# A change to a kernel

A Trainium2 kernel in raw Bass. Each change is traced through the code before it is run; then its result is given, and at the end why.

## The inputs

From the reference program:

~~~python
kernel_name = 'mk_macaron_d1_jaxref_r8_6b26a0'
_drawn_inputs = setup_inputs
def setup_inputs(seed: int=0):
    np.random.seed(seed)
    _w = jnp.asarray
    def _L0_attn_setup():
        import jax, jax.numpy as jnp
        import numpy as np
        HEADS = 8
        BLOCK = 32
        key = jax.random.key(seed)
        ks = jax.random.split(key, 4)
        b, n, d, f = (4, 512, 128, 128)
        x = jax.random.normal(ks[0], (b, n, d), dtype=jnp.float32)
        w_qkv = jax.random.normal(ks[1], (3 * d, d), dtype=jnp.float32) * d ** (-0.5)
        w_out = jax.random.normal(ks[2], (d, d), dtype=jnp.float32) * d ** (-0.5)
        b_out = jnp.zeros((d,), dtype=jnp.float32)
        proj = jax.random.normal(ks[3], (HEADS, d // HEADS, f), dtype=jnp.float32) * (d // HEADS) ** (-0.5)
        return {'x': x, 'w_qkv': w_qkv, 'w_out': w_out, 'b_out': b_out, 'proj': proj}
    _L0_attn_in = _L0_attn_setup()
    def _L0_ffn_setup():
        import jax, jax.numpy as jnp
        import numpy as np
        HIDDEN = 128
        INTER = 512
        key = jax.random.key(seed)
        k1, k2, k3, k4, k5 = jax.random.split(key, 5)
        hidden_states = jax.random.normal(k1, (4, 256, HIDDEN), dtype=jnp.float32)
        W1 = jax.random.normal(k2, (HIDDEN, INTER), dtype=jnp.float32) * (1.0 / np.sqrt(HIDDEN))
        b1 = jax.random.normal(k3, (INTER,), dtype=jnp.float32) * 0.02
        W2 = jax.random.normal(k4, (INTER, HIDDEN), dtype=jnp.float32) * (1.0 / np.sqrt(INTER))
        b2 = jax.random.normal(k5, (HIDDEN,), dtype=jnp.float32) * 0.02
        return {'hidden_states': hidden_states, 'W1': W1, 'b1': b1, 'W2': W2, 'b2': b2}
    _L0_ffn_in = _L0_ffn_setup()
    _d = {'L0_attn_x': _L0_attn_in['x'], 'L0_attn_w_qkv': _L0_attn_in['w_qkv'], 'L0_attn_w_out': _L0_attn_in['w_out'], 'L0_attn_b_out': _L0_attn_in['b_out'], 'L0_attn_proj': _L0_attn_in['proj'], 'L0_ffn_W1': _L0_ffn_in['W1'], 'L0_ffn_b1': _L0_ffn_in['b1'], 'L0_ffn_W2': _L0_ffn_in['W2'], 'L0_ffn_b2': _L0_ffn_in['b2']}
    _x0 = _d['L0_attn_x']
    _d['L0_attn_x'] = jax.random.normal(jax.random.fold_in(jax.random.key(seed), 1), (4, 512, 128), dtype=_x0.dtype)
    del _x0
    return _d
def setup_inputs(seed=0):
    import zlib
    import numpy as np
    out = dict(_drawn_inputs(seed))
    spreads = {'L0_attn_b_out': (0.0, 0.1)}
    factors = {'L0_attn_proj': 4.806, 'L0_ffn_b1': 5.173, 'L0_ffn_b2': 3.11}
    for name, (base, spread) in spreads.items():
        noise = np.random.default_rng([zlib.crc32(name.encode()), seed]).standard_normal(out[name].shape)
        drawn = base * np.exp(spread * noise) if base else spread * noise
        out[name] = jnp.asarray(drawn.astype(out[name].dtype))
    for name, factor in factors.items():
        out[name] = (out[name] * factor).astype(out[name].dtype)
    return out
~~~

## The kernel

This version passes the check below. Parts that the changes do not touch are left out, as marked.

~~~python
from contextlib import ExitStack
import concourse.bass as bass
from concourse import mybir
F32 = mybir.dt.float32
F32R = mybir.dt.float32r
ALU = mybir.AluOpType
ACT = mybir.ActivationFunctionType
P = 128
D = 128
INTER = 512
NI = INTER // P
HEADS = 8
HD = D // HEADS
F = 128
BLOCK = 32
CHUNK = 512
NT = CHUNK // P
NB = P // BLOCK
VW = HD + 1
ROWS = 4 * HD
GROUP = 2
NG = HEADS // GROUP
# ... lines 23 to 25 left out
def macaron_kernel(nc, x, w_qkv, w_out, b_out, proj, W1, b1, W2, b2, out):
    B, N, _ = x.shape
    NC = B * N // CHUNK
    x_chunks = x.rearrange("b n d -> (b n) d").rearrange("(c t p) d -> c p t d", p=P, t=NT)
    out_chunks = out.rearrange("b n d -> (b n) d").rearrange("(c t p) d -> c p t d", p=P, t=NT)
    with ExitStack() as ctx:
        def sb(name, shape, dt=F32):
            return ctx.enter_context(nc.sbuf_tensor(name, shape, dt))
        def sem(name):
            return ctx.enter_context(nc.semaphore(name))
        w1 = sb("w1", [P, INTER])
        w1_hi = sb("w1_hi", [P, INTER], F32R)
        w1_lo = sb("w1_lo", [P, INTER], F32R)
        w2 = sb("w2", [P, NI, D])
# ... lines 40 to 44 left out
        wout_rows = sb("wout_rows", [P, D])
        woutT = sb("woutT", [P, D])
        proj_rows = sb("proj_rows", [ROWS, HEADS, F])
        proj_round = sb("proj_round", [ROWS, HEADS, F], F32R)
        proj_packed = sb("proj_packed", [ROWS + 1, HEADS, F], F32R)
        bias_rows = sb("bias_rows", [NI + 1, D])
        bias_cols = sb("bias_cols", [P, NI + 1])
        bout_bc = sb("bout_bc", [P, D])
# ... lines 53 to 62 stand in the diff
        gap_sq = [sb(f"gap_sq{k}", [P, NT]) for k in range(3)]
        both = [sb(f"both{k}", [P, NT, 2]) for k in range(3)]
        spread = [sb(f"spread{k}", [P, NT]) for k in range(3)]
        mean = [sb(f"mean{k}", [P, NT]) for k in range(3)]
        var_eps = [sb(f"var_eps{k}", [P, NT]) for k in range(3)]
        rstd = [sb(f"rstd{k}", [P, NT]) for k in range(3)]
        xn = [sb(f"xn{k}", [P, NT, D]) for k in range(3)]
        xnT_hi = [sb(f"xnT_hi{k}", [P, CHUNK], F32R) for k in range(3)]
        xnT_lo = [sb(f"xnT_lo{k}", [P, CHUNK], F32R) for k in range(3)]
        hidden = [sb(f"hidden{k}", [P, NI, CHUNK]) for k in range(2)]
# ... lines 73 to 75 left out
        qk_packed = sb("qk_packed", [ROWS + 1, 2, HEADS, CHUNK], F32R)
        expo = sb("expo", [P, 2, 2, CHUNK])
        feat = sb("feat", [P, FEAT_BUFS, 2, CHUNK])
        scores_sb = sb("scores_sb", [P, 2, GROUP, NT, BLOCK])
        v_blocks = sb("v_blocks", [P, NT, HEADS, NB, VW])
        z = sb("z", [P, 2, HEADS // 2, NB])
        z_inv = sb("z_inv", [P, 2, HEADS // 2, NB])
# ... lines 83 to 92 stand in the diff
        w_act = sem("w_act")
        consts = sem("consts")
        w_turned = sem("w_turned")
        w_split = sem("w_split")
        turned = [sem(f"turned{k}") for k in range(3)]
        hidden_sum = [sem(f"hidden_sum{k}") for k in range(2)]
        y_sum = [sem(f"y_sum{k}") for k in range(2)]
        y_turned = [sem(f"y_turned{k}") for k in range(2)]
# ... lines 101 to 108 left out
        scores_out = sem("scores_out")
        xn_hi = [sem(f"xn_hi{k}") for k in range(3)]
        hidden_ready = [sem(f"hidden_ready{k}") for k in range(2)]
        y_ready = [sem(f"y_ready{k}") for k in range(2)]
        qk_hi_ready = sem("qk_hi_ready")
        v_ready = sem("v_ready")
        attnT_ready = sem("attnT_ready")
        stat_part = [sem(f"stat_part{k}") for k in range(3)]
        xn_ready = [sem(f"xn_ready{k}") for k in range(3)]
        xn_lo = [sem(f"xn_lo{k}") for k in range(3)]
        feat_ready = sem("feat_ready")
        z_part = sem("z_part")
        attn_ready = sem("attn_ready")
        x1_ready = sem("x1_ready")
        x2_ready = sem("x2_ready")
        x3_ready = sem("x3_ready")
# ... lines 125 to 145 stand in the diff
                    for r in (0, 2 * HD):
                        sp.dma_start(qk_packed[r:r + HD, s, :, :].bitcast(F32),
                                     qk_hi[:, s, :].bitcast(F32)).then_inc(qk_moved, 16)
                wait(sp, qk_lo_ready, c + 1)
                for s in range(2):
                    for r in (HD, 3 * HD):
                        sp.dma_start(qk_packed[r:r + HD, s, :, :].bitcast(F32),
                                     qk_lo[:, s, :].bitcast(F32)).then_inc(qk_moved, 16)
# ... lines 154 to 169 stand in the diff
            sp.wait_ge(stored, 16 * NC)
        @block.tensor
        def _(pe):
            def turn_normed(k, c, bank):
                for t in range(NT):
                    wait(pe, xn_ready[k], NT * c + t + 1)
                    mm = pe.transpose(bank[:, t * P:(t + 1) * P], xn[k][:, t, :], ident[:, :])
                mm.then_inc(turned[k], 1)
            def split_product(bank, w_hi, w_lo, k, tokens=slice(0, CHUNK)):
# ... lines 179 to 193 stand in the diff
                    mm = pe.transpose(bank[:, t * P:(t + 1) * P], yT[k][:, t * P:(t + 1) * P], ident[:, :])
                mm.then_inc(y_turned[k], 1)
            def qk_product(c):
                wait(pe, xn_hi[1], c + 1)
                wait(pe, xn_lo[1], c + 1)
                for s in range(2):
                    mm = split_product(wide[0][:, s, :], wqk_hi[:, s, :], wqk_lo[:, s, :], 1)
                mm.then_inc(qk_sum, 1)
            def v_product(c):
                for t in range(NT):
                    bank, tokens = wide[1][:, 0, t * D:(t + 1) * D], slice(t * P, (t + 1) * P)
                    pe.matmul(bank, xnT_hi[1][:, tokens], wv_hi[:, :], start=True, stop=False)
                    pe.matmul(bank, xnT_hi[1][:, tokens], wv_lo[:, :], start=False, stop=False)
                    mm = pe.matmul(bank, xnT_lo[1][:, tokens], wv_hi[:, :], start=False, stop=True)
                mm.then_inc(v_sum, 1)
            def feature_product(c, h):
                for s in range(2):
                    mm = pe.matmul(wide[h % 2][:, s, :], proj_packed[:, h, :], qk_packed[:, s, h, :],
                                   start=True, stop=True)
                mm.then_inc(t_sum, 1)
# ... lines 214 to 224 stand in the diff
            def mix(c, g):
                wait(pe, scores_out, NG * c + g + 1)
                for hh in range(GROUP):
# ... lines 228 to 234 stand in the diff
                mm.then_inc(mixed, 1)
            def turn_attn(c, bank):
                wait(pe, attn_ready, 2 * c + 2)
                for j in range(NB):
                    mm = pe.transpose(bank[:, j * P:(j + 1) * P],
                                      attn[:, j, :, :].rearrange("p h d -> p (h d)"), ident[:, :])
                mm.then_inc(attn_turned, 1)
            def out_product(c, bank):
                wait(pe, attnT_ready, c + 1)
                for t in range(NT):
                    mm = pe.matmul(bank[:, t * D:(t + 1) * D],
# ... lines 246 to 371 stand in the diff
                wait(act, turned[k], c + 1)
                nc.scalar.copy(xnT_hi[k][:, :], bank).then_inc(xn_hi[k], 1)
            def relu(k, c, i, bank):
                wait(act, hidden_sum[k], NI * c + i + 1)
                nc.scalar.activation(hidden[k][:, i, :], bank, ACT.Relu,
                                     bias=bias_cols[:, i:i + 1]).then_inc(hidden_ready[k], 1)
            def y_out(k, c, bank):
                wait(act, y_sum[k], c + 1)
                nc.scalar.activation(yT[k][:, :], bank, ACT.Identity, bias=bias_cols[:, NI:NI + 1],
                                     scale=0.5).then_inc(y_ready[k], 1)
            def exp(c, h):
                wait(act, t_sum, HEADS * c + h + 1)
                wait(act, feat_ready, HEADS * c + h - 1)
                nc.scalar.activation(expo[:, h % 2, :, :], wide[h % 2][:, :, :], ACT.Exp,
                                     bias=minus_one[:, 0:1]).then_inc(exp_done, 1)
            def scores_copy(c, g):
# ... lines 388 to 394 stand in the diff
                nc.scalar.copy(qk_hi[:, :, :], wide[0][:, :, :]).then_inc(qk_hi_ready, 1)
            def v_copy(c):
                wait(act, v_sum, c + 1)
                wait(act, mixed, NG * c)
                for j in range(NB):
# ... lines 400 to 468 stand in the diff
                base = 4 * c
                for t in range(NT):
                    bn = nc.vector.bn_stats(stats[k][:, t, :], src[:, t, :])
                bn.then_inc(stat_part[k], 1)
                even, odd = stats[k][:, :, 0:3], stats[k][:, :, 3:6]
# ... lines 474 to 479 left out
                nc.vector.tensor_scalar(spread[k][:, :], both[k][:, :, 1], 1.0 / D, EPS, ALU.mult, ALU.add).then_inc(stat_part[k], 1)
# ... lines 481 to 483 left out
            def norm_apply(k, c, src):
                wait(dve, rstd_ready[k], c + 1)
                for t in range(NT):
                    nc.vector.tensor_scalar(xn[k][:, t, :], src[:, t, :], mean[k][:, t:t + 1],
                                            rstd[k][:, t:t + 1], ALU.subtract, ALU.mult).then_inc(xn_ready[k], 1)
            def normed_lo(k, c, bank):
                wait(dve, xn_hi[k], c + 1)
                nc.vector.tensor_tensor(xnT_lo[k][:, :], bank, xnT_hi[k][:, :].bitcast(F32),
                                        ALU.subtract).then_inc(xn_lo[k], 1)
            def feature(c, h):
                wait(dve, exp_done, HEADS * c + h + 1)
                wait(dve, scored, HEADS * c + h + 1 - FEAT_BUFS if h >= FEAT_BUFS else HEADS * c)
                nc.vector.scalar_tensor_tensor(
                    out=feat[:, h % FEAT_BUFS, :, :], in0=expo[:, h % 2, :, :], scalar=1.0,
# ... lines 498 to 504 stand in the diff
                wait(dve, z_part, 4 * c + 2 * half + 1)
                nc.vector.reciprocal(z_inv[:, half, :, :], z[:, half, :, :]).then_inc(z_part, 1)
                wait(dve, z_part, 4 * c + 2 * half + 2)
                wait(dve, attn_turned, c)
                nc.vector.tensor_tensor(
                    attn[:, :, n * half:n * (half + 1), :].rearrange("p j h d -> p h j d"),
# ... lines 511 to 577 stand in the diff
                nc.vector.tensor_copy(wqk_hi[:, s, :].rearrange("p (d h) -> p d h", h=HEADS),
                                      turned_w[:, s, :].rearrange("p (h d) -> p d h", h=HEADS)).then_inc(w_split, 1)
            nc.vector.tensor_copy(wv_hi[:, :], turned_w[:, 2, :]).then_inc(w_split, 1)
            dve.wait_ge(w_split, 5)
            for s in range(2):
                nc.vector.tensor_tensor(wqk_lo[:, s, :].rearrange("p (d h) -> p d h", h=HEADS),
                                        turned_w[:, s, :].rearrange("p (h d) -> p d h", h=HEADS),
                                        wqk_hi[:, s, :].rearrange("p (d h) -> p d h", h=HEADS).bitcast(F32),
                                        ALU.subtract).then_inc(w_split, 1)
            nc.vector.tensor_tensor(wv_lo[:, :], turned_w[:, 2, :], wv_hi[:, :].bitcast(F32),
                                    ALU.subtract).then_inc(w_split, 1)
            nc.vector.tensor_copy(woutT[:, :], turned_w[:, 3, :]).then_inc(w_split, 1)
            dve.wait_ge(w_loaded[W_PROJ], 16 * 4)
            nc.vector.tensor_copy(proj_round[:, :, :], proj_rows[:, :, :]).then_inc(w_split, 1)
            nc.vector.tensor_copy(proj_packed[0:2 * HD, :, :], proj_rows[0:2 * HD, :, :]).then_inc(w_split, 1)
# ... lines 593 to 613 stand in the diff
                wait(pool, stat_part[k], 4 * (c + 1))
                nc.gpsimd.tensor_tensor(rstd[k][:, :], var_eps[k][:, :], minus_half[:, :], ALU.pow).then_inc(rstd_ready[k], 1)
            def add_bout(c):
                wait(pool, x1_ready, c + 1)
                wait(pool, x2_ready, c)
# ... lines 619 to 631 stand in the diff
            pool.wait_ge(pool_set, 2)
# ... lines 633 to 648 stand in the diff
    import numpy as _np
    import concourse.bacc as _bacc
    from concourse import mybir as _mybir
    from concourse.bass_utils import run_bass_kernel_spmd as _run
    nc = _bacc.Bacc("TRN2", target_bir_lowering=False, num_devices=1)
# ... lines 654 to 663 left out
~~~

## The check

Each version is built for the chip and then run in the instruction-level simulator with its race detector on. The run must end, and the outputs must be finite and agree with the reference within bounds. A version can fail by a data race, a semaphore race, a deadlock, NaN or inf, wrong values, a read of memory that it has not written, or a refusal by the build. The simulator fills memory that was never written with NaN and refuses most reads of bytes that still belong to an earlier tile. The race detector takes semaphore waits and drains, with what follows from them, as order. Queue order serves between TensorE's matmuls and transposes, except in the row-tile case below; on another engine it does not order a compute instruction's write after an earlier compute instruction's read, whatever the distance. It also counts as data races, when nothing orders them, two engines on one PSUM bank and 32-partition quadrant, reads included; two matmuls from different row tiles of one tiling mode into one bank and quadrant; and two Pool instructions in which different Q7 cores both read or both write the same 16 partitions, the cores being counted from each operand's start partition. A wait on an engine's compute instruction covers its earlier compute instructions. Most reads of SBUF or PSUM bytes last written under another tensor's name are refused, padding included.

## Change 1, to the kernel above

~~~diff
--- before.py
+++ after.py
@@ -53,10 +53,11 @@
         ident = sb("ident", [P, P])
         minus_half = sb("minus_half", [P, NT])
         minus_one = sb("minus_one", [P, 1])
-        x_in = sb("x_in", [P, NT, D])
+        x_in = sb("x_in", [P, NC, NT, D])
         x1 = sb("x1", [P, NT, D])
         x1_bout = sb("x1_bout", [P, NT, D])
         x2 = sb("x2", [P, NT, D])
+        x2_kept = sb("x2_kept", [P, NT, D])
         x3 = sb("x3", [P, NT, D])
         stats = [sb(f"stats{k}", [P, NT, 6]) for k in range(3)]
         gap = [sb(f"gap{k}", [P, NT]) for k in range(3)]
@@ -83,10 +84,12 @@
         attn = sb("attn", [P, NB, HEADS, HD])
         attnT = sb("attnT", [P, NT, NB, BLOCK])
         wide = [ctx.enter_context(nc.psum_tensor(f"wide{i}", [P, 2, CHUNK], F32)) for i in range(2)]
-        S = [ctx.enter_context(nc.psum_tensor(f"S{i}", [P, CHUNK], F32))[:, :] for i in range(2)]
-        O = ctx.enter_context(nc.psum_tensor("O", [P, 2, CHUNK], F32))
+        S = ctx.enter_context(nc.psum_tensor("S", [P, CHUNK], F32))[:, :]
+        O = ctx.enter_context(nc.psum_tensor("O", [P, CHUNK], F32))[:, :]
+        X = [ctx.enter_context(nc.psum_tensor(f"X{i}", [P, CHUNK], F32))[:, :] for i in range(2)]
         w_loaded = [sem(f"w_loaded{i}") for i in range(7)]
-        x_loaded = sem("x_loaded")
+        x_first = sem("x_first")
+        x_rest = sem("x_rest")
         qk_moved = sem("qk_moved")
         stored = sem("stored")
         pool_set = sem("pool_set")
@@ -125,21 +128,19 @@
         qk_lo_ready = sem("qk_lo_ready")
         rstd_ready = [sem(f"rstd_ready{k}") for k in range(3)]
         x1_bout_ready = sem("x1_bout_ready")
+        x2_kept_ready = sem("x2_kept_ready")
         W_W1, W_QKV, W_BIAS, W_W2, W_PROJ, W_OUT, W_BOUT = range(7)
         def wait(eng, semaphore, count):
             if not isinstance(count, int) or count > 0:
                 eng.wait_ge(semaphore, count)
         block = ctx.enter_context(nc.Block())
         def schedule(eng, step):
-            step(0, True, None)
+            step(0, ffn_a=False, prepare=True, ffn_b=False)
             with eng.Fori(1, NC - 1) as c:
-                step(c, True, True)
-            step(NC - 1, None, True)
+                step(c, ffn_a=True, prepare=True, ffn_b=True)
+            step(NC - 1, ffn_a=False, prepare=False, ffn_b=True)
         @block.sync
         def _(sp):
-            def load_x(c):
-                wait(sp, x1_ready, c)
-                sp.dma_start(x_in[:, :, :], x_chunks[c]).then_inc(x_loaded, 16)
             def move_qk(c):
                 wait(sp, qk_hi_ready, c + 1)
                 for s in range(2):
@@ -154,16 +155,17 @@
             def store(c):
                 wait(sp, x3_ready, c + 1)
                 sp.dma_start(out_chunks[c], x3[:, :, :]).then_inc(stored, 16)
-            def step(c, ffn_a, ffn_b):
-                if ffn_a is not None:
-                    load_x(c + 1)
+            def step(c, ffn_a, prepare, ffn_b):
+                if prepare:
                     move_qk(c + 1)
-                if ffn_b is not None:
+                if ffn_b:
                     store(c - 1)
-            load_x(0)
+            sp.dma_start(x_in[:, 0, :, :], x_chunks[0]).then_inc(x_first, 16)
             sp.dma_start(w1[:, :], W1).then_inc(w_loaded[W_W1], 16)
             sp.dma_start(wqkv_rows[:, :, :], w_qkv.rearrange("(s r) d -> r s d", s=3)).then_inc(w_loaded[W_QKV], 16)
             sp.dma_start(w2[:, :, :], W2.rearrange("(i p) d -> p i d", p=P)).then_inc(w_loaded[W_W2], 16)
+            for c in range(1, NC):
+                sp.dma_start(x_in[:, c, :, :], x_chunks[c]).then_inc(x_rest, 16)
             move_qk(0)
             schedule(sp, step)
             store(NC - 1)
@@ -179,15 +181,14 @@
                 pe.matmul(bank, w_hi, xnT_hi[k][:, tokens], start=True, stop=False)
                 pe.matmul(bank, w_lo, xnT_hi[k][:, tokens], start=False, stop=False)
                 return pe.matmul(bank, w_hi, xnT_lo[k][:, tokens], start=False, stop=True)
-            def ffn_up(k, half, pair):
-                for i in range(2):
-                    cols = slice((2 * half + i) * P, (2 * half + i + 1) * P)
-                    split_product(pair[:, i, :], w1_hi[:, cols], w1_lo[:, cols], 2 * k).then_inc(hidden_sum[k], 1)
-            def ffn_down(k, c, bank):
-                for i in range(NI):
-                    wait(pe, hidden_ready[k], NI * c + i + 1)
-                    mm = pe.matmul(bank, w2[:, i, :], hidden[k][:, i, :], start=(i == 0), stop=(i == NI - 1))
-                mm.then_inc(y_sum[k], 1)
+            def ffn_up(k, i, bank):
+                cols = slice(i * P, (i + 1) * P)
+                split_product(bank, w1_hi[:, cols], w1_lo[:, cols], 2 * k).then_inc(hidden_sum[k], 1)
+            def ffn_down(k, c, i, bank):
+                wait(pe, hidden_ready[k], NI * c + i + 1)
+                mm = pe.matmul(bank, w2[:, i, :], hidden[k][:, i, :], start=(i == 0), stop=(i == NI - 1))
+                if i == NI - 1:
+                    mm.then_inc(y_sum[k], 1)
             def turn_y(k, c, bank):
                 wait(pe, y_ready[k], c + 1)
                 for t in range(NT):
@@ -214,11 +215,13 @@
             def score(c, h):
                 g = h // GROUP
                 wait(pe, feat_ready, HEADS * c + h + 1)
+                if h and h % GROUP == 0:
+                    wait(pe, scores_out, NG * c + h // GROUP)
                 for t in range(NT):
                     for j in range(NB):
                         tok = slice(t * P + j * BLOCK, t * P + (j + 1) * BLOCK)
                         col = ((h % GROUP) * NT + t) * BLOCK
-                        mm = pe.matmul(S[g % 2][j * BLOCK:(j + 1) * BLOCK, col:col + BLOCK],
+                        mm = pe.matmul(S[j * BLOCK:(j + 1) * BLOCK, col:col + BLOCK],
                                        feat[:, h % FEAT_BUFS, 1, tok], feat[:, h % FEAT_BUFS, 0, tok],
                                        start=True, stop=True)
                 mm.then_inc(scored, 1)
@@ -228,7 +231,7 @@
                     h = g * GROUP + hh
                     col = (h % (HEADS // 2)) * NB * VW
                     for t in range(NT):
-                        mm = pe.matmul(O[t * BLOCK:(t + 1) * BLOCK, h // (HEADS // 2), col:col + NB * VW],
+                        mm = pe.matmul(O[t * BLOCK:(t + 1) * BLOCK, col:col + NB * VW],
                                        scores_sb[:, g % 2, hh, t, :],
                                        v_blocks[:, t, h, :, :].rearrange("p j w -> p (j w)"),
                                        start=True, stop=True)
@@ -246,126 +249,130 @@
                                    attnT[:, t, :, :].rearrange("p j q -> p (j q)"), woutT[:, :],
                                    start=True, stop=True)
                 mm.then_inc(out_sum, 1)
-            def step(c, ffn_a, ffn_b):
-                O0, O1 = O[:, 0, :], O[:, 1, :]
+            def ffn_a_early(c):
+                wait(pe, xn_lo[0], c + 1)
+                for i in range(NI):
+                    if i >= 2:
+                        wait(pe, hidden_ready[0], NI * c + i - 1)
+                    ffn_up(0, i, X[i % 2])
+                wait(pe, hidden_ready[0], NI * c + 3)
+                for i in range(NI):
+                    ffn_down(0, c, i, X[0])
+                turn_y(0, c, X[1])
+            def step(c, ffn_a, prepare, ffn_b):
                 wait(pe, qk_moved, 8 * 16 * (c + 1))
-                wait(pe, qk_lo_ready, c + 1)
                 feature_product(c, 0)
+                if ffn_b:
+                    turn_normed(2, c - 1, X[0])
                 wait(pe, v_ready, NB * (c + 1))
                 feature_product(c, 1)
-                wait(pe, x2_ready, c)
+                if ffn_a:
+                    turn_normed(0, c + 1, X[1])
                 score(c, 0)
                 wait(pe, feat_ready, HEADS * c + 1)
                 feature_product(c, 2)
+                if ffn_a:
+                    wait(pe, xn_lo[2], c)
+                    wait(pe, xn_lo[0], c + 2)
+                    ffn_up(0, 0, X[0])
+                    ffn_up(0, 1, X[1])
                 score(c, 1)
-                if ffn_b is not None:
-                    turn_normed(2, c - 1, O1)
                 wait(pe, feat_ready, HEADS * c + 2)
                 feature_product(c, 3)
-                wait(pe, attnT_ready, c)
+                if ffn_a:
+                    wait(pe, hidden_ready[0], NI * (c + 1) + 1)
+                    ffn_up(0, 2, X[0])
+                    wait(pe, hidden_ready[0], NI * (c + 1) + 2)
+                    ffn_up(0, 3, X[1])
                 score(c, 2)
-                if ffn_a is not None:
-                    wait(pe, xn_lo[2], c)
-                    turn_normed(0, c + 1, O1)
+                wait(pe, x2_ready, c)
+                mix(c, 0)
                 wait(pe, feat_ready, HEADS * c + 3)
                 feature_product(c, 4)
+                if ffn_a:
+                    wait(pe, hidden_ready[0], NI * (c + 1) + 3)
+                    ffn_down(0, c + 1, 0, X[0])
+                    ffn_down(0, c + 1, 1, X[0])
                 score(c, 3)
-                if ffn_a is not None:
-                    wait(pe, xn_lo[0], c + 2)
-                    wait(pe, feat_ready, HEADS * c + 4)
-                    ffn_up(0, 0, wide[1])
-                mix(c, 0)
-                if ffn_a is not None:
-                    wait(pe, feat_ready, HEADS * c + 5)
-                    ffn_up(0, 1, wide[0])
-                    wait(pe, hidden_ready[0], NI * (c + 1) + 2)
-                else:
-                    wait(pe, feat_ready, HEADS * c + 4)
+                wait(pe, feat_ready, HEADS * c + 4)
                 feature_product(c, 5)
-                wait(pe, scores_out, NG * c + 1)
+                if ffn_a:
+                    ffn_down(0, c + 1, 2, X[0])
+                    ffn_down(0, c + 1, 3, X[0])
                 score(c, 4)
-                if ffn_a is not None:
-                    wait(pe, hidden_ready[0], NI * (c + 1) + 4)
-                else:
-                    wait(pe, feat_ready, HEADS * c + 5)
+                mix(c, 1)
+                wait(pe, feat_ready, HEADS * c + 5)
                 feature_product(c, 6)
+                if ffn_a:
+                    turn_y(0, c + 1, X[1])
                 score(c, 5)
-                if ffn_a is not None:
-                    ffn_down(0, c + 1, O1)
-                mix(c, 1)
+                if ffn_b:
+                    wait(pe, xn_lo[2], c)
+                    ffn_up(1, 0, X[0])
                 wait(pe, feat_ready, HEADS * c + 6)
                 feature_product(c, 7)
-                wait(pe, scores_out, NG * c + 2)
                 score(c, 6)
-                if ffn_a is not None:
-                    turn_y(0, c + 1, O1)
+                wait(pe, attn_ready, 2 * c + 1)
+                mix(c, 2)
+                if ffn_b:
+                    if ffn_a:
+                        wait(pe, x1_ready, c + 2)
+                    ffn_up(1, 1, X[1])
                 score(c, 7)
-                if ffn_a is not None:
-                    wait(pe, x1_ready, c + 2)
-                else:
-                    wait(pe, xn_lo[2], c)
-                mix(c, 2)
-                if ffn_b is not None:
-                    wait(pe, xn_lo[2], c)
+                if ffn_b:
+                    wait(pe, hidden_ready[1], NI * (c - 1) + 1)
+                    ffn_up(1, 2, X[0])
+                    wait(pe, hidden_ready[1], NI * (c - 1) + 2)
+                    ffn_up(1, 3, X[1])
+                mix(c, 3)
+                if prepare:
+                    if ffn_b:
+                        wait(pe, hidden_ready[1], NI * (c - 1) + 3)
+                    turn_normed(1, c + 1, X[0])
                     wait(pe, feat_ready, HEADS * c + 7)
-                    ffn_up(1, 0, wide[0])
+                    qk_product(c + 1)
+                if ffn_b:
+                    wait(pe, hidden_ready[1], NI * c)
+                turn_attn(c, X[1])
+                if prepare:
                     wait(pe, feat_ready, HEADS * c + 8)
-                    ffn_up(1, 1, wide[1])
-                mix(c, 3)
-                if ffn_a is not None:
-                    wait(pe, scores_out, NG * c + 3)
-                    turn_normed(1, c + 1, S[0])
-                    if ffn_b is not None:
-                        wait(pe, hidden_ready[1], NI * (c - 1) + 2)
-                    else:
-                        wait(pe, feat_ready, HEADS * c + 7)
-                    qk_product(c + 1)
-                wait(pe, scores_out, NG * c + 4)
-                turn_attn(c, S[1])
-                if ffn_b is not None:
-                    ffn_down(1, c - 1, O1)
-                out_product(c, O0)
-                if ffn_a is not None:
-                    if ffn_b is not None:
-                        wait(pe, hidden_ready[1], NI * c)
-                    else:
-                        wait(pe, feat_ready, HEADS * c + 8)
                     v_product(c + 1)
-                if ffn_b is not None:
-                    wait(pe, xn_lo[1], c + 2 if ffn_a is not None else c + 1)
-                    wait(pe, scores_out, NG * c + 3)
-                    turn_y(1, c - 1, S[0])
+                out_product(c, O)
+                if ffn_b:
+                    for i in range(NI):
+                        ffn_down(1, c - 1, i, X[0])
+                    turn_y(1, c - 1, X[1])
             pe.wait_ge(consts, 1)
-            turn_normed(0, 0, O[:, 1, :])
             pe.wait_ge(w_loaded[W_BIAS], 32)
-            pe.transpose(S[0][:, 0:NI + 1], bias_rows[:, :], ident[0:NI + 1, 0:NI + 1]).then_inc(w_turned, 1)
+            pe.transpose(S[:, 0:NI + 1], bias_rows[:, :], ident[0:NI + 1, 0:NI + 1]).then_inc(w_turned, 1)
+            turn_normed(0, 0, X[1])
             pe.wait_ge(w_loaded[W_QKV], 16)
             for s in range(3):
                 pe.transpose(wide[1][:, 0, s * D:(s + 1) * D], wqkv_rows[:, s, :], ident[:, :])
             pe.wait_ge(w_loaded[W_OUT], 16)
             pe.transpose(wide[1][:, 0, 3 * D:4 * D], wout_rows[:, :], ident[:, :]).then_inc(w_turned, 1)
             pe.wait_ge(w_split, 2)
-            pe.wait_ge(xn_lo[0], 1)
-            ffn_up(0, 0, wide[0])
+            pe.wait_ge(w_loaded[W_W2], 16)
+            ffn_a_early(0)
+            turn_normed(1, 0, X[0])
             pe.wait_ge(w_split, 9)
-            ffn_up(0, 1, wide[1])
-            pe.wait_ge(w_loaded[W_W2], 16)
-            ffn_down(0, 0, O[:, 1, :])
-            turn_y(0, 0, O[:, 0, :])
-            turn_normed(1, 0, S[0])
             qk_product(0)
             v_product(0)
-            pe.wait_ge(w_split, 14)
-            pe.wait_ge(consts, 6)
+            pe.wait_ge(x1_ready, 1)
+            turn_normed(0, 1, X[1])
+            ffn_a_early(1)
+            pe.wait_ge(w_split, 12)
+            pe.wait_ge(consts, 7)
             schedule(pe, step)
-            pe.wait_ge(y_ready[1], NC - 1)
-            turn_normed(2, NC - 1, O[:, 1, :])
+            turn_normed(2, NC - 1, X[0])
             pe.wait_ge(xn_lo[2], NC)
-            ffn_up(1, 0, wide[0])
-            ffn_up(1, 1, wide[1])
-            pe.wait_ge(x2_ready, NC)
-            ffn_down(1, NC - 1, O[:, 0, :])
-            turn_y(1, NC - 1, O[:, 1, :])
+            ffn_up(1, 0, wide[0][:, 0, :])
+            ffn_up(1, 1, wide[0][:, 1, :])
+            ffn_up(1, 2, wide[1][:, 0, :])
+            ffn_up(1, 3, wide[1][:, 1, :])
+            for i in range(NI):
+                ffn_down(1, NC - 1, i, X[0])
+            turn_y(1, NC - 1, O)
         @block.scalar
         def _(act):
             def normed_hi(k, c, bank):
@@ -388,7 +395,7 @@
                 wait(act, scored, HEADS * c + GROUP * (g + 1))
                 wait(act, mixed, NG * c + g - 1)
                 nc.scalar.copy(scores_sb[:, g % 2, :, :, :].rearrange("p h t q -> p (h t q)"),
-                               S[g % 2][:, 0:GROUP * NT * BLOCK]).then_inc(scores_out, 1)
+                               S[:, 0:GROUP * NT * BLOCK]).then_inc(scores_out, 1)
             def qk_copy(c):
                 wait(act, qk_sum, c + 1)
                 wait(act, qk_moved, 8 * 16 * c)
@@ -400,69 +407,78 @@
                     rows = slice(j * BLOCK, (j + 1) * BLOCK)
                     nc.scalar.copy(v_blocks[rows, :, :, j, 0:HD].rearrange("p t h d -> p (t h) d"),
                                    wide[1][rows, 0, :].rearrange("p (th d) -> p th d", d=HD)).then_inc(v_ready, 1)
-            def step(c, ffn_a, ffn_b):
-                exp(c, 0)
-                exp(c, 1)
-                exp(c, 2)
-                scores_copy(c, 0)
-                if ffn_b is not None:
-                    normed_hi(2, c - 1, O[:, 1, :])
-                exp(c, 3)
-                if ffn_a is not None:
-                    normed_hi(0, c + 1, O[:, 1, :])
-                exp(c, 4)
-                scores_copy(c, 1)
-                if ffn_a is not None:
-                    relu(0, c + 1, 0, wide[1][:, 0, :])
-                    relu(0, c + 1, 1, wide[1][:, 1, :])
-                    relu(0, c + 1, 2, wide[0][:, 0, :])
-                    relu(0, c + 1, 3, wide[0][:, 1, :])
-                exp(c, 5)
-                exp(c, 6)
-                scores_copy(c, 2)
-                if ffn_a is not None:
-                    y_out(0, c + 1, O[:, 1, :])
-                exp(c, 7)
-                scores_copy(c, 3)
-                if ffn_b is not None:
-                    relu(1, c - 1, 0, wide[0][:, 0, :])
-                    relu(1, c - 1, 1, wide[0][:, 1, :])
-                    relu(1, c - 1, 2, wide[1][:, 0, :])
-                    relu(1, c - 1, 3, wide[1][:, 1, :])
-                if ffn_a is not None:
-                    normed_hi(1, c + 1, S[0][:, :])
-                    qk_copy(c + 1)
+            def attn_copy(c):
                 wait(act, attn_turned, c + 1)
                 wait(act, out_sum, c)
                 nc.scalar.copy(attnT[:, :, :, :].rearrange("p t j q -> p j t q"),
-                               S[1][:, :].rearrange("p (j t q) -> p j t q", j=NB, t=NT)).then_inc(attnT_ready, 1)
-                if ffn_b is not None:
-                    y_out(1, c - 1, O[:, 1, :])
-                if ffn_a is not None:
+                               X[1].rearrange("p (j t q) -> p j t q", j=NB, t=NT)).then_inc(attnT_ready, 1)
+            def step(c, ffn_a, prepare, ffn_b):
+                exp(c, 0)
+                if ffn_b:
+                    normed_hi(2, c - 1, X[0])
+                exp(c, 1)
+                if ffn_a:
+                    normed_hi(0, c + 1, X[1])
+                exp(c, 2)
+                if ffn_a:
+                    relu(0, c + 1, 0, X[0])
+                    relu(0, c + 1, 1, X[1])
+                scores_copy(c, 0)
+                exp(c, 3)
+                if ffn_a:
+                    relu(0, c + 1, 2, X[0])
+                    relu(0, c + 1, 3, X[1])
+                exp(c, 4)
+                scores_copy(c, 1)
+                exp(c, 5)
+                if ffn_a:
+                    y_out(0, c + 1, X[0])
+                exp(c, 6)
+                scores_copy(c, 2)
+                if ffn_b:
+                    relu(1, c - 1, 0, X[0])
+                exp(c, 7)
+                if ffn_b:
+                    relu(1, c - 1, 1, X[1])
+                scores_copy(c, 3)
+                if ffn_b:
+                    relu(1, c - 1, 2, X[0])
+                    relu(1, c - 1, 3, X[1])
+                if prepare:
+                    normed_hi(1, c + 1, X[0])
+                    qk_copy(c + 1)
+                attn_copy(c)
+                if prepare:
                     v_copy(c + 1)
+                if ffn_b:
+                    y_out(1, c - 1, X[0])
             act.dma_start(bias_rows[0:NI, :], b1.rearrange("(i p) -> i p", p=P)).then_inc(w_loaded[W_BIAS], 16)
             act.dma_start(bias_rows[NI:NI + 1, :], b2.rearrange("(a d) -> a d", a=1)).then_inc(w_loaded[W_BIAS], 16)
             act.dma_start(wout_rows[:, :], w_out).then_inc(w_loaded[W_OUT], 16)
             for r in range(0, ROWS, HD):
                 act.dma_start(proj_rows[r:r + HD, :, :], proj.rearrange("h d f -> d h f")).then_inc(w_loaded[W_PROJ], 16)
             act.dma_start(bout_bc[:, :], b_out.rearrange("(a d) -> a d", a=1).broadcast_to([P, D])).then_inc(w_loaded[W_BOUT], 16)
-            normed_hi(0, 0, O[:, 1, :])
             act.wait_ge(w_turned, 1)
-            nc.scalar.copy(bias_cols[:, 0:NI], S[0][:, 0:NI])
-            nc.scalar.mul(bias_cols[:, NI:NI + 1], S[0][:, NI:NI + 1], 0.5).then_inc(w_act, 1)
+            nc.scalar.copy(bias_cols[:, 0:NI], S[:, 0:NI])
+            nc.scalar.mul(bias_cols[:, NI:NI + 1], S[:, NI:NI + 1], 0.5).then_inc(w_act, 1)
+            normed_hi(0, 0, X[1])
             act.wait_ge(w_act, 1)
             for i in range(NI):
-                relu(0, 0, i, wide[i // 2][:, i % 2, :])
-            y_out(0, 0, O[:, 1, :])
-            normed_hi(1, 0, S[0][:, :])
+                relu(0, 0, i, X[i % 2])
+            y_out(0, 0, X[0])
+            normed_hi(1, 0, X[0])
             qk_copy(0)
-            act.wait_ge(consts, 6)
+            act.wait_ge(consts, 7)
             v_copy(0)
+            normed_hi(0, 1, X[1])
+            for i in range(NI):
+                relu(0, 1, i, X[i % 2])
+            y_out(0, 1, X[0])
             schedule(act, step)
-            normed_hi(2, NC - 1, O[:, 1, :])
+            normed_hi(2, NC - 1, X[0])
             for i in range(NI):
                 relu(1, NC - 1, i, wide[i // 2][:, i % 2, :])
-            y_out(1, NC - 1, O[:, 0, :])
+            y_out(1, NC - 1, X[0])
         @block.vector
         def _(dve):
             def norm_stats(k, c, src):
@@ -498,7 +514,7 @@
                     in1=wide[h % 2][:, :, :], op0=ALU.min, op1=ALU.max).then_inc(feat_ready, 1)
             def divide(c, half):
                 n = HEADS // 2
-                sums = O[:, half, 0:n * NB * VW].rearrange("p (h j w) -> p h j w", h=n, j=NB)
+                sums = O[:, 0:n * NB * VW].rearrange("p (h j w) -> p h j w", h=n, j=NB)
                 wait(dve, mixed, NG * c + 2 * (half + 1))
                 nc.vector.tensor_scalar(z[:, half, :, :], sums[:, :, :, HD], Z_EPS, None,
                                         ALU.add).then_inc(z_part, 1)
@@ -511,67 +527,66 @@
                     sums[:, :, :, 0:HD],
                     z_inv[:, half, :, :].rearrange("p h (j a) -> p h j a", a=1).broadcast_to([P, n, NB, HD]),
                     ALU.mult).then_inc(attn_ready, 1)
-            def step(c, ffn_a, ffn_b):
-                O0, O1 = O[:, 0, :], O[:, 1, :]
+            def step(c, ffn_a, prepare, ffn_b):
+                if ffn_b:
+                    norm_apply(2, c - 1, x2)
+                if ffn_a:
+                    norm_stats(0, c + 1, x_in[:, c + 1, :, :])
                 feature(c, 0)
-                if ffn_b is not None:
-                    norm_apply(2, c - 1, x2)
+                if ffn_b:
+                    normed_lo(2, c - 1, X[0])
+                if ffn_a:
+                    norm_apply(0, c + 1, x_in[:, c + 1, :, :])
                 feature(c, 1)
-                if ffn_a is not None:
-                    wait(dve, x_loaded, 16 * (c + 2))
-                    norm_stats(0, c + 1, x_in)
-                feature(c, 2)
-                if ffn_a is not None:
-                    norm_apply(0, c + 1, x_in)
-                if ffn_b is not None:
-                    normed_lo(2, c - 1, O1)
-                feature(c, 3)
-                if ffn_a is not None:
-                    normed_lo(0, c + 1, O1)
-                feature(c, 4)
-                feature(c, 5)
+                if ffn_a:
+                    normed_lo(0, c + 1, X[1])
+                for h in range(2, 6):
+                    feature(c, h)
+                divide(c, 0)
                 feature(c, 6)
-                divide(c, 0)
+                if ffn_a:
+                    ffn_a_residual(c + 1)
+                    norm_stats(1, c + 1, x1)
                 feature(c, 7)
-                if ffn_a is not None:
-                    wait(dve, y_turned[0], c + 2)
-                    wait(dve, x1_bout_ready, c + 1)
-                    add_residual(x1, x_in, O1, x1_ready)
-                    wait(dve, x1_ready, c + 2)
-                    norm_stats(1, c + 1, x1)
+                if prepare:
                     norm_apply(1, c + 1, x1)
                 divide(c, 1)
-                if ffn_a is not None:
-                    normed_lo(1, c + 1, S[0][:, :])
+                if prepare:
+                    normed_lo(1, c + 1, X[0])
                     qk_lo_part(c + 1)
                 wait(dve, out_sum, c + 1)
                 wait(dve, x1_bout_ready, c + 1)
-                if ffn_b is not None:
-                    wait(dve, y_turned[1], c)
-                    if ffn_a is None:
-                        wait(dve, stored, 16 * (c - 1))
-                    add_residual(x3, x2, S[0], x3_ready)
-                wait(dve, x3_ready, c)
-                add_residual(x2, x1_bout, O0, x2_ready)
+                if ffn_b:
+                    wait(dve, x2_kept_ready, c)
+                add_residual(x2, x1_bout, O, x2_ready)
                 wait(dve, x2_ready, c + 1)
                 norm_stats(2, c, x2)
+                if ffn_b:
+                    wait(dve, y_turned[1], c)
+                    if not prepare:
+                        wait(dve, stored, 16 * (c - 1))
+                    add_residual(x3, x2_kept, X[1], x3_ready)
+            def ffn_a_residual(c):
+                wait(dve, y_turned[0], c + 1)
+                wait(dve, x1_bout_ready, c)
+                add_residual(x1, x_in[:, c, :, :], X[1], x1_ready)
+                wait(dve, x1_ready, c + 1)
             def add_residual(dst, src, bank, ready):
-                nc.vector.tensor_tensor(dst[:, :, :].rearrange("p t d -> p (t d)"),
-                                        src[:, :, :].rearrange("p t d -> p (t d)"), bank,
+                nc.vector.tensor_tensor(dst[:, :, :], src[:, :, :], bank.rearrange("p (t d) -> p t d", d=D),
                                         ALU.add).then_inc(ready, 1)
             def qk_lo_part(c):
                 wait(dve, qk_hi_ready, c + 1)
                 wait(dve, qk_moved, 8 * 16 * c)
                 nc.vector.tensor_tensor(qk_lo[:, :, :], wide[0][:, :, :], qk_hi[:, :, :].bitcast(F32),
                                         ALU.subtract).then_inc(qk_lo_ready, 1)
-            dve.wait_ge(x_loaded, 16)
-            norm_stats(0, 0, x_in)
+            dve.wait_ge(x_first, 16)
+            norm_stats(0, 0, x_in[:, 0, :, :])
             dve.wait_ge(w_loaded[W_W1], 16)
             nc.vector.tensor_copy(w1_hi[:, :], w1[:, :]).then_inc(w_split, 1)
             dve.wait_ge(w_split, 1)
             nc.vector.tensor_tensor(w1_lo[:, :], w1[:, :], w1_hi[:, :].bitcast(F32), ALU.subtract).then_inc(w_split, 1)
-            norm_apply(0, 0, x_in)
-            normed_lo(0, 0, O[:, 1, :])
+            norm_apply(0, 0, x_in[:, 0, :, :])
+            normed_lo(0, 0, X[1])
             dve.wait_ge(w_turned, 2)
             turned_w = wide[1][:, 0, :].rearrange("p (s c) -> p s c", c=D)
             for s in range(2):
@@ -593,21 +608,24 @@
             dve.wait_ge(w_split, 10)
             nc.vector.tensor_tensor(proj_packed[2 * HD:ROWS, :, :], proj_rows[2 * HD:ROWS, :, :],
                                     proj_round[2 * HD:ROWS, :, :].bitcast(F32), ALU.subtract).then_inc(w_split, 1)
-            nc.vector.memset(proj_packed[ROWS:ROWS + 1, :, :].bitcast(F32), 1.0).then_inc(w_split, 1)
-            nc.vector.memset(qk_packed[ROWS:ROWS + 1, :, :, :].bitcast(F32), 1.0).then_inc(w_split, 1)
-            dve.wait_ge(y_turned[0], 1)
-            add_residual(x1, x_in, O[:, 0, :], x1_ready)
-            dve.wait_ge(x1_ready, 1)
+            dve.wait_ge(x_rest, 16 * (NC - 1))
+            norm_stats(0, 1, x_in[:, 1, :, :])
+            ffn_a_residual(0)
             norm_stats(1, 0, x1)
+            norm_apply(0, 1, x_in[:, 1, :, :])
             norm_apply(1, 0, x1)
-            normed_lo(1, 0, S[0][:, :])
+            normed_lo(1, 0, X[0])
             qk_lo_part(0)
+            normed_lo(0, 1, X[1])
+            ffn_a_residual(1)
+            norm_stats(1, 1, x1)
             schedule(dve, step)
             norm_apply(2, NC - 1, x2)
-            normed_lo(2, NC - 1, O[:, 1, :])
+            normed_lo(2, NC - 1, X[0])
             dve.wait_ge(y_turned[1], NC)
+            dve.wait_ge(x2_kept_ready, NC)
             dve.wait_ge(stored, 16 * (NC - 1))
-            add_residual(x3, x2, O[:, 1, :], x3_ready)
+            add_residual(x3, x2_kept, O, x3_ready)
         @block.gpsimd
         def _(pool):
             def reciprocal_root(k, c):
@@ -619,13 +637,19 @@
                 nc.gpsimd.tensor_tensor(x1_bout[:, :, :], x1[:, :, :],
                                         bout_bc[:, :].rearrange("p (a d) -> p a d", a=1).broadcast_to([P, NT, D]),
                                         ALU.add).then_inc(x1_bout_ready, 1)
-            def step(c, ffn_a, ffn_b):
-                if ffn_a is not None:
+            def keep_x2(c):
+                nc.gpsimd.tensor_copy(x2_kept[:, :, :], x2[:, :, :]).then_inc(x2_kept_ready, 1)
+            def step(c, ffn_a, prepare, ffn_b):
+                if ffn_a:
                     reciprocal_root(0, c + 1)
+                if ffn_b:
+                    keep_x2(c - 1)
+                if ffn_a:
                     reciprocal_root(1, c + 1)
+                reciprocal_root(2, c)
+                if prepare:
                     add_bout(c + 1)
-                reciprocal_root(2, c)
-                if ffn_b is not None:
+                if ffn_b:
                     wait(pool, stored, 16 * c)
             nc.gpsimd.memset(minus_half[:, :], -0.5).then_inc(pool_set, 1)
             nc.gpsimd.memset(ident[:, :], 0.0).then_inc(pool_set, 1)
@@ -633,16 +657,23 @@
             nc.gpsimd.affine_select(out=ident[:, :], in_=ident[:, :], compare_op=ALU.not_equal, fill=1.0,
                                     base=0, pattern=[[-1, P]], channel_multiplier=1).then_inc(consts, 1)
             reciprocal_root(0, 0)
-            nc.gpsimd.memset(minus_one[:, :], -1.0)
+            nc.gpsimd.memset(minus_one[:, :], -1.0).then_inc(pool_set, 1)
+            pool.wait_ge(pool_set, 3)
+            nc.gpsimd.memset(proj_packed[ROWS:ROWS + 1, :, :].bitcast(F32), 1.0)
+            nc.gpsimd.memset(qk_packed[ROWS:ROWS + 1, :, :, :].bitcast(F32), 1.0).then_inc(consts, 1)
+            pool.wait_ge(consts, 2)
             nc.gpsimd.memset(v_blocks[:, :, :, :, :], 0.0).then_inc(consts, 1)
-            pool.wait_ge(consts, 2)
+            pool.wait_ge(consts, 3)
             for j in range(NB):
                 nc.gpsimd.memset(v_blocks[j * BLOCK:(j + 1) * BLOCK, :, :, j, HD:VW], 1.0).then_inc(consts, 1)
-                pool.wait_ge(consts, 3 + j)
+                pool.wait_ge(consts, 4 + j)
             pool.wait_ge(w_loaded[W_BOUT], 16)
+            reciprocal_root(0, 1)
             reciprocal_root(1, 0)
             add_bout(0)
+            reciprocal_root(1, 1)
             schedule(pool, step)
+            keep_x2(NC - 1)
 _INS = ['L0_attn_x', 'L0_attn_w_qkv', 'L0_attn_w_out', 'L0_attn_b_out', 'L0_attn_proj',
         'L0_ffn_W1', 'L0_ffn_b1', 'L0_ffn_W2', 'L0_ffn_b2']
 def kernel(**inputs):
~~~

### Trace

1. The diff, in order.
   - SBUF: x_in grows to [P, NC, NT, D] and x2_kept is new.
   - PSUM: one S bank, one O bank, and X[0] and X[1]. x_loaded splits into x_first and x_rest, and x2_kept_ready is new.
   - schedule: three flags. The SP queue loads every chunk up front.
   - PE: ffn_up and ffn_down go one bank at a time; score gains a scores_out wait; mix uses one O bank; prologue, step and tail are rewritten.
   - ACT and DVE: same order of ideas, on X. x3 now adds x2_kept.
   - Pool: keep_x2, the ones-row memsets, and consts now counts to 7.

2. Sizes. NC = 4*512/512 = 4, so step 0, Fori with c = 1 and 2, then step 3. PSUM is wide 2*2, S 1, O 1, X 2, which is 8 banks. SBUF grows by 6 + 2 KiB per partition. The new add_residual views `bank` as (t d), which matches [P, NT, D].

3. Loads. `x_rest` receives 3 DMAs and the only wait is 16*3 = 48, the full count. `x_first` has one DMA and a wait at 16. No partial count is used.

4. Pool constants. pool_set reaches 3 with minus_one. The memset on row 64 starts at another partition, so its core numbering differs from that of the full-height memsets; `pool.wait_ge(pool_set, 3)` stands before it and `consts` 2 after it. consts runs ident 1, rows 2, v_blocks 3, ones 4 to 7, against waits of 3 and `4 + j`. PE and ACT both wait for 7. The Trainium skill's GPSIMD page says consecutive Pool instructions are no barrier between cores; these waits supply it. w_split is now 2 + 3 + 3 + 1 + 3 = 12, the new PE wait.

5. Prologue banks. X[1] takes turn_normed(0,0); ffn_a_early(0) waits xn_lo[0] >= 1. X[0] is rewritten by up 2 after hidden_ready 1, by down after 3; X[1] by up 3 after 2, by turn_y after y_ready, which follows relu 3. turn_normed(1,0,X[0]) follows y_ready. turn_normed(0,1,X[1]) follows `x1_ready, 1`. ffn_a_early(1) on X[0] follows xn_lo[1] >= 1 inside qk_product. v_product over turned_w follows w_split 9.

6. Can the prologue cycle? DVE runs stats(0,1), residual(0), stats(1,0), apply(0,1), apply(1,0). Pool answers with root(0,1), root(1,0), add_bout(0), root(1,1). ACT waits consts 7, which needs only Pool's own instructions and stat_part[0] = 4. residual(1) waits y_turned[0] 2 and x1_bout_ready 1, both produced by then. The overwrite of x1 follows add_bout(0) by that wait and apply(1,0) through xn_ready[1], turned[1] and the later turn_y. No cycle.

7. Removed PE wait on qk_lo_ready: does feature_product overwrite wide[0] under qk_lo_part? `qk_moved, 8*16*(c+1)` needs all eight DMAs, four of them issued after qk_lo_ready. It is implied.

8. S with one bank. score(c,2) waits scores_out 4c+1, h = 4 waits 4c+2, h = 6 waits 4c+3. h = 0 follows mix(c-1,3), which waited 4c. scores_copy(0) needs scored 8c+2, and score(1) is issued before score(2). No conflict, no cycle.

9. O with one bank. Heads 4 to 7 reuse columns 0 to 271. mix(c,2) follows `attn_ready, 2*c+1`, the last read in divide(c,0). divide(c,0) starts at mixed 4c+2, and mix(c,2) is the next PE write to O. out_product follows attnT_ready, hence attn_ready 2c+2. mix(c+1,0) follows `x2_ready`.

10. Middle trip c = 1 on X.
   - X[0]: turn_normed(2,0), released by xn_lo[2] >= 1; up 0; up 2 after hidden 9; down after 11; y_out read before turn_y; up(1,0); up(1,2) after hidden_ready[1] 1; turn_normed(1,2) after 3; down(1) after qk_product's xn_lo[1].
   - X[1]: turn_normed(0,2), up 1, up 3, turn_y, up(1,1) after x1_ready 3, up(1,3) after 2, turn_attn after 4, turn_y(1) after attnT_ready.
   At c = 2, turn_normed(0,3,X[1]) meets the x3 read of step 1: it waits xn_ready[0] from norm_apply(0,3), later on DVE than that read. Closed.

11. Cycle test at c = 1. PE turn_y(0) needs ACT exp 5 then y_out; exp 5 needs product 5 and feature 3, issued before. DVE divide(c,0) stands after feature 5 and needs mix(c,1), which comes before PE waits for feature 5. score 6 needs feature 6, after divide(c,0). up(1,1) needs residual after feature 6, while feature 7 needs exp 7, which needs relu(1,0), already fed by up(1,0). mix 3 needs scores_copy 3 after relu 1. attn_copy precedes v_copy as turn_attn precedes v_product on PE. It all advances.

12. keep_x2(c-1) has no wait of its own. Is x2 ready? The preceding root(2,c-1) waits stat_part[2] >= 4c, posted by DVE after norm_stats, which waited x2_ready c. The next write of x2 waits x2_kept_ready c; DVE's own readers were passed through rstd_ready and xn_hi. Does it overwrite x2_kept under the x3 read? Pool ends step c with `wait(pool, stored, 16*c)`, after x3 chunk c-1. Safe, the tail keep_x2(3) included.

13. x3 in step 2 rewrites x3 with no stored wait of its own. norm_apply(0,3) on DVE needs rstd_ready[0] 4, from Pool root(0,3), issued after Pool waited stored >= 16. At c = 3 the wait is 32, in the tail 48. All ordered.

14. Tail and last trip. c = 3 has no ffn_a: X[1] was freed by x3 of step 2, before feature(3,0) on DVE. turn_normed(2,3,X[0]) follows y_ready[1]. wide is free after feat_ready 32 in score 7. O is free because xn_ready[2] comes after the x2 add. The last ffn_down accumulates unbroken in X[0].

15. Accumulation: the step interleaves ffn_down 0,1 and 2,3 with scores and feature products, but none of these touches X[0], so no first_mm clears its bits.

16. Weighing. One operand rests on the builder: `x_in[:, c + 1, :, :]` with a loop register, element aligned and at most chunk 3. The riskiest ordering is the x3 rewrite, closed by Pool's `wait(pool, stored, 16 * c)` through rstd_ready[0]. No fault was found, so the forecast is a pass.

Verdict before the run: it passes the check (chance of passing: 88 in 100).

### Result

The version passed the check.

## Why change 1 passed

A near version failed with a data race:

~~~text
RaceCondition: Serialization hazard (Pool instruction with Q7 core 4 writing SBUF partitions 64-79 then Pool instruction with Q7 core 0 writing SBUF partitions 64-79): the earlier instruction is Pool instruction #10 and engine Pool is only synchronized with Pool instructions through #6 when the current instruction issues; two Q7 cores both reading, or both writing, the same 16 SBUF partitions at the same time can corrupt data and hang the Pool engine (seen on trn2 hardware). Make the Pool engine wait for the earlier instruction's completion before it issues the current one.
Earlier instruction:
[cut]
~~~

From that version to this one:

~~~diff
--- before.py
+++ after.py
@@ -362,5 +362,5 @@
             turn_normed(0, 1, X[1])
             ffn_a_early(1)
-            pe.wait_ge(w_split, 13)
+            pe.wait_ge(w_split, 12)
             pe.wait_ge(consts, 7)
             schedule(pe, step)
@@ -658,5 +658,6 @@
                                     base=0, pattern=[[-1, P]], channel_multiplier=1).then_inc(consts, 1)
             reciprocal_root(0, 0)
-            nc.gpsimd.memset(minus_one[:, :], -1.0)
+            nc.gpsimd.memset(minus_one[:, :], -1.0).then_inc(pool_set, 1)
+            pool.wait_ge(pool_set, 3)
             nc.gpsimd.memset(proj_packed[ROWS:ROWS + 1, :, :].bitcast(F32), 1.0)
             nc.gpsimd.memset(qk_packed[ROWS:ROWS + 1, :, :, :].bitcast(F32), 1.0).then_inc(consts, 1)
~~~

The change moves the ones-row memsets from the Vector engine to Pool, and that is where it could most easily have broken. ROWS = 4 * 16 = 64, so `proj_packed[ROWS:ROWS + 1, :, :]` starts at partition 64. Q7 cores are counted from the operand's start partition, so there core 0 serves partitions 64-79. In the full-height instructions just before, `memset(minus_one[:, :], -1.0)` and `reciprocal_root(0, 0)`, core 4 serves those partitions.

The rule, given by the check and the message, is that two Pool instructions may not have different cores writing the same 16 partitions unless a wait for the earlier one's completion or an explicit drain on Pool stands between them. The Trainium skill's GPSIMD page agrees that consecutive Pool instructions are no barrier between cores.

Here minus_one increments pool_set, whose two earlier increments come from minus_half and ident, and `pool.wait_ge(pool_set, 3)` stands before the row memset. A wait on an engine's compute instruction covers its earlier compute instructions, so it also covers reciprocal_root.

The near version lacked both the increment and the wait. It also had PE wait for `w_split` 13, where the printed code makes 12 increments; that is a second fault, which the message does not report. Its message names core 4 then core 0, both writing 64-79, with Pool synchronized only through #6 while the earlier instruction is #10. Core 0 on 64-79 points to a row memset that starts at partition 64; the earlier one is a full-height Pool write that no Pool wait yet covers, and since the instruction text is cut, the message does not show which. On the other side, `pool.wait_ge(consts, 2)` separates the rows from the full-height v_blocks memset.

On a chip. No chip run of this version is shown, and a pass in the simulator leaves that open.

The trace in hindsight. The forecast was right. Step 4 decided it: it saw that the row 64 memset has a different core numbering and closed it with `pool.wait_ge(pool_set, 3)` before and `consts` 2 after, which is what the near version's message bears out. Step 16 ranked the x3 rewrite as riskiest; the printed near run shows the Pool row memset as the place that broke.



Steps 6 and 12 rest partly on the four stat_part increments per chunk, some of which stand in left-out lines. The result settles the one doubt left open in step 16, the loop-register index in `x_in[:, c + 1, :, :]`: the build accepted it.

To carry over. When a memset on a single high partition row moves onto Pool, count the Q7 cores from that operand's start partition, and look for a wait on completion or an explicit drain between it and each neighbouring Pool instruction that writes the same 16 partitions from another start.
